# A change to a kernel

A Trainium2 kernel in raw Bass. Each change is traced through the code before it is run; then its result is given, and at the end why.

## The inputs

From the reference program:

~~~python
kernel_name = 'mk_seq_preln_d1_jaxref_r8_d16aee'
_drawn_inputs = setup_inputs
def setup_inputs(seed: int=0):
    np.random.seed(seed)
    _w = jnp.asarray
    def _L0_attn_setup():
        import jax, jax.numpy as jnp
        import numpy as np
        LN_EPS = 1e-05
        def _phi(x):
            return jax.nn.elu(x) + 1.0
        key = jax.random.key(seed)
        ks = jax.random.split(key, 5)
        B, N, D = (4, 1024, 128)
        s = 1.0 / np.sqrt(D)
        return {'H': jax.random.normal(ks[0], (B, N, D), dtype=jnp.float32), 'W_qkv': jax.random.normal(ks[1], (3 * D, D), dtype=jnp.float32) * s, 'b_qkv': jax.random.normal(ks[2], (3 * D,), dtype=jnp.float32) * 0.01, 'W_proj': jax.random.normal(ks[3], (D, D), dtype=jnp.float32) * s, 'b_proj': jax.random.normal(ks[4], (D,), dtype=jnp.float32) * 0.01, 'gamma': jnp.ones((D,), dtype=jnp.float32), 'beta': jnp.zeros((D,), dtype=jnp.float32)}
    _L0_attn_in = _L0_attn_setup()
    def _L0_ffn_setup():
        import jax, jax.numpy as jnp
        import numpy as np
        D_MODEL = 128
        HIDDEN = 512
        N_EXPERTS = 8
        TOP_K = 2
        key = jax.random.key(seed)
        k_x, k_r, k_w1, k_w2 = jax.random.split(key, 4)
        x = jax.random.normal(k_x, (2, 128, D_MODEL), dtype=jnp.float32)
        Wr = jax.random.normal(k_r, (D_MODEL, N_EXPERTS), dtype=jnp.float32) * 0.02
        W1 = jax.random.normal(k_w1, (N_EXPERTS, D_MODEL, HIDDEN), dtype=jnp.float32) * 0.02
        W2 = jax.random.normal(k_w2, (N_EXPERTS, HIDDEN, D_MODEL), dtype=jnp.float32) * 0.02
        return {'x': x, 'Wr': Wr, 'W1': W1, 'W2': W2}
    _L0_ffn_in = _L0_ffn_setup()
    _d = {'L0_attn_H': _L0_attn_in['H'], 'L0_attn_W_qkv': _L0_attn_in['W_qkv'], 'L0_attn_b_qkv': _L0_attn_in['b_qkv'], 'L0_attn_W_proj': _L0_attn_in['W_proj'], 'L0_attn_b_proj': _L0_attn_in['b_proj'], 'L0_attn_gamma': _L0_attn_in['gamma'], 'L0_attn_beta': _L0_attn_in['beta'], 'L0_ffn_Wr': _L0_ffn_in['Wr'], 'L0_ffn_W1': _L0_ffn_in['W1'], 'L0_ffn_W2': _L0_ffn_in['W2']}
    _x0 = _d['L0_attn_H']
    _d['L0_attn_H'] = jax.random.normal(jax.random.fold_in(jax.random.key(seed), 1), (16, 256, 128), dtype=_x0.dtype)
    del _x0
    return _d
def setup_inputs(seed=0):
    import zlib
    import numpy as np
    out = dict(_drawn_inputs(seed))
    spreads = {'L0_attn_gamma': (1.0, 0.2), 'L0_attn_beta': (0.0, 0.1)}
    factors = {'L0_ffn_Wr': 4.756, 'L0_ffn_W1': 4.547, 'L0_ffn_W2': 4.492}
    for name, (base, spread) in spreads.items():
        noise = np.random.default_rng([zlib.crc32(name.encode()), seed]).standard_normal(out[name].shape)
        drawn = base * np.exp(spread * noise) if base else spread * noise
        out[name] = jnp.asarray(drawn.astype(out[name].dtype))
    for name, factor in factors.items():
        out[name] = (out[name] * factor).astype(out[name].dtype)
    return out
~~~

## The kernel

This version passes the check below. Parts that the changes do not touch are left out, as marked.

~~~python
from contextlib import ExitStack
import concourse.bass as bass
from concourse import mybir
ALU = mybir.AluOpType
ACT = mybir.ActivationFunctionType
AX = mybir.AxisListType
F32 = mybir.dt.float32
F16 = mybir.dt.float16
BF16 = mybir.dt.bfloat16
I32 = mybir.dt.int32
P = 128
LN_EPS = 1e-5
DEN_MIN = 1e-6
NEG_HUGE = -3.0e38
class Item:
    def __init__(self, unroll, j, c, j_min=0):
        self.unroll, self.j, self.c = unroll, j, c
        self.n = unroll * j + c
        self.least = unroll * (j if isinstance(j, int) else j_min) + c
    def slot(self, k):
        return self.c % k
    def round(self):
        return self.j + self.c // self.unroll
    def least_round(self):
        return self.least // self.unroll
def build(nc, x, wqkv_t, b_all, wproj_t, gamma, beta, w_router, w1, w2, out):
    D = wproj_t.shape[0]
    TOK = x.shape[0] * x.shape[1] * x.shape[2] // D
    E = w_router.shape[1]
    HID = w1.shape[1] // E
    HEADS = 16
    HD = D // HEADS
    CH = HID // P
    TB = 2
    SEQ = TB * P
    NB = TOK // SEQ
    VW = D + HEADS
    UB = 4
    PT = 2 * TB
    REGION = TOK + P
    ROW = D + 4
    MEAN, RSTD, GATE, TOKEN = D, D + 1, D + 2, D + 3
    NT = TOK // P + E - 1
    UT = 6
    LAG_B, LAG_T = 8, 5
    assert D == P and NB % UB == 0 and HID % P == 0
    R = SEQ // HEADS
    assert R == HEADS == 16
    rows_dram = nc.dram_tensor("expert_rows", [E * REGION, ROW], F32, kind="Internal").ap()
    with ExitStack() as ctx:
        def sb(name, shape, dt=F32):
            return ctx.enter_context(nc.sbuf_tensor(name, shape, dt))
        def ps(name, shape):
            return ctx.enter_context(nc.psum_tensor(name, shape, F32))
        def sem(name):
            return ctx.enter_context(nc.semaphore(name))
# ... lines 57 to 66 left out
        bias_f = sb("bias_f", [P, 5 * D])
        bias_mean = sb("bias_mean", [P, 1])
        bias_r = sb("bias_r", [P, 5 * D])
        bias_s = sb("bias_s", [P, 5 * D])
        bias3 = sb("bias3", [P, 5 * D], BF16)
        bias_h = sb("bias_h", [P, 5 * D], BF16)
# ... lines 73 to 75 left out
        before = sb("before", [P, P], F16)
# ... lines 77 to 79 left out
        neg_half = sb("neg_half", [P, 3, TB])
        first_key = sb("first_key", [P, PT, E])
        token_no = sb("token_no", [P, NB * TB], I32)
# ... lines 83 to 87 left out
        pad_rows = sb("pad_rows", [P, ROW])
        x_sb = sb("x_sb", [P, NB, SEQ])
        stat1 = sb("stat1", [P, 2, TB, 6])
        moments = sb("moments", [P, 2, 3, TB, 2])
# ... lines 92 to 103 left out
        den = sb("den", [P, 2, TB, HEADS])
        rden = sb("rden", [P, 2, TB, HEADS])
# ... lines 106 to 110 left out
        rows = sb("rows", [P, UB, TB, ROW])
        stat3 = sb("stat3", [P, 2, TB, 6])
        logits = sb("logits", [P, PT, E])
        top1 = sb("top1", [P, PT])
# ... lines 115 to 117 left out
        chosen = sb("chosen", [P, PT, E], F16)
        rest = sb("rest", [P, PT, E])
        top2 = sb("top2", [P, PT])
        diff = sb("diff", [P, PT])
        gap = sb("gap", [P, PT])
        exp_gap = sb("exp_gap", [P, PT])
        gate_den = sb("gate_den", [P, PT])
        n_chosen = sb("n_chosen", [P, E])
        seen = sb("seen", [P, E], F16)
        pos_sel = sb("pos_sel", [P, PT, E])
        pos = sb("pos", [P, 2, PT], I32)
# ... lines 129 to 156 left out
        num_ps = bank[5][:, 0:TB * VW].rearrange("p (t c) -> p t c", t=TB)
# ... lines 158 to 165 left out
        S = {n: sem(n) for n in (
# ... lines 167 to 181 left out
        x_in = [sem(f"x_in{c}") for c in range(4)]
        rows_free = [sem(f"rows_free{h}") for h in range(UB)]
        got_in = [sem(f"got_in{h}") for h in range(UT)]
        out_done = [sem(f"out_done{h}") for h in range(UT)]
        X_CHUNKS = [(0, 1), (1, 2), (2, 4), (4, NB)]
        def pass_1(eng, step):
            def peeled(s):
                def at(lag):
                    return Item(UB, (s - lag) // UB, (s - lag) % UB) if 0 <= s - lag < NB else None
                step(s, at)
            first = 2 * UB
            for s in range(first):
                peeled(s)
            with eng.Fori(first // UB, NB // UB) as j:
                for u in range(UB):
                    step(u, lambda lag: Item(UB, j, u - lag, first // UB))
            for s in range(NB, NB + LAG_B):
                peeled(s)
        def pass_2(eng, step):
            def peeled(s):
                def at(lag):
                    return Item(UT, (s - lag) // UT, (s - lag) % UT) if 0 <= s - lag < NT else None
                step(at)
# ... lines 205 to 212 left out
        def pair(b):
            return UB // 2 * b.j + b.c // 2
        def span(b1, b5, b6):
            there = [k for k, b in enumerate((b1, b5, b6)) if b is not None]
            return (there[0], there[-1] + 1) if there else (0, 0)
        def u_count(b1, b5, b6):
            return next(b.n + lag for b, lag in ((b1, 1), (b5, 5), (b6, 6)) if b is not None)
        def x_tile(b, t):
            return x_sb[:, bass.ds(b.n, 1), t * D:t * D + D].rearrange("p a d -> p (a d)")
# ... lines 222 to 224 left out
            def load_x(c):
                lo, hi = X_CHUNKS[c]
                sp.dma_start(x_sb[:, lo:hi, :], x[:, lo:hi, :]).then_inc(x_in[c], 16)
# ... lines 228 to 239 left out
            def step(at):
                t = at(0)
                if t is not None:
                    row = sp.value_load(tile_row[0:1, bass.ds(t.n, 1)], min_val=0, max_val=E * REGION - P)
                    if t.least >= UT:
                        sp.wait_ge(S["done_ready"], t.n - UT + 1)
                    sp.dma_start(got[:, t.slot(UT), :], rows_dram[bass.ds(row, P), :])\
                      .then_inc(got_in[t.slot(UT)], 16)
# ... lines 248 to 251 left out
        def _(pool):
# ... lines 253 to 270 left out
            for m, pat in parts:
                g.affine_select(out=m, in_=m, compare_op=ALU.is_ge, fill=0.0, base=HD - 1,
                                pattern=[[-a, n] for a, n in pat], channel_multiplier=-1)\
                 .then_inc(S["pool_const"], 1)
            def more_constants():
                g.memset(before[:, :], 1.0).then_inc(S["mask_step"], 1)
                g.memset(upto[:, :, :], 1.0).then_inc(S["mask_step"], 1)
                pool.wait_ge(S["mask_step"], 7)
                g.affine_select(out=before[:, :], in_=before[:, :], compare_op=ALU.is_gt, fill=0.0, base=0,
                                pattern=[[1, P]], channel_multiplier=-1)
                g.affine_select(out=upto[:, :, :], in_=upto[:, :, :], compare_op=ALU.is_ge, fill=0.0,
                                base=0, pattern=[[1, E], [-1, E]], channel_multiplier=0)
                g.iota(first_key[:, :, :], pattern=[[0, PT], [-1, E]], base=E, channel_multiplier=0,
                       allow_small_or_imprecise_dtypes=True)
                g.iota(seen[:, :], pattern=[[REGION // P, E]], base=1, channel_multiplier=0,
                       allow_small_or_imprecise_dtypes=True)
                g.iota(token_no[:, :].rearrange("p (b t) -> p b t", t=TB), pattern=[[SEQ, NB], [1, TB]],
                       base=0, channel_multiplier=TB)
                g.iota(region_base[:, :], pattern=[[REGION, E]], base=P, channel_multiplier=0,
                       allow_small_or_imprecise_dtypes=True)
                g.iota(step_128[:, :, :], pattern=[[0, E], [P, TOK // P]], base=0, channel_multiplier=0,
                       allow_small_or_imprecise_dtypes=True)
                g.iota(tile_no[:, :], pattern=[[1, NT]], base=0, channel_multiplier=0,
                       allow_small_or_imprecise_dtypes=True)
                g.iota(tile_end[:, :], pattern=[[P, NT]], base=P, channel_multiplier=0,
                       allow_small_or_imprecise_dtypes=True).then_inc(S["pool_const"], 1)
            def write_padding():
                each = E // UB
                for h in range(UB):
                    g.dma_start(rows_dram.rearrange("(e r) c -> r e c", e=E)[0:P, each * h:each * (h + 1)],
                                pad_rows[:, :].unsqueeze(1).to_broadcast([P, each, ROW]))\
                     .then_inc(rows_free[h], 16)
            def scatter(b, last, tile):
                g.indirect_dma_start(
                    out=rows_dram, in_=rows[:, (b.c - (not last)) % UB, tile, :],
                    out_offset=bass.IndirectOffsetOnAxis(
                        ap=pos[:, (b.c // 2) % 2, TB * last + tile:TB * last + tile + 1], axis=0),
                    in_offset=None, bounds_check=E * REGION - 1, oob_is_err=False)\
                 .then_inc(rows_free[(b.c - (not last)) % UB], 16)
            def step(u, at):
                b1, b2, b5, b6, b7, b8 = at(1), at(2), at(5), at(6), at(7), at(8)
                going = next(((b, last) for b, last in ((b7, 0), (b8, 1))
                              if b is not None and b.c % 2 == 1), None)
                if going:
                    if not going[1]:
                        pool.wait_ge(S["pos_done"], pair(b7) + 1)
                        pool.wait_ge(S["row_tail_done"], b7.n + 1)
                        pool.sem_inc(S["passed_gate"], 1)
                    scatter(*going, 0)
                    scatter(*going, 1)
                lo, hi = span(b1, b5, b6)
                if lo < hi:
                    pool.wait_ge(S["eps_added"], u_count(b1, b5, b6))
                    w = moments[:, u % 2, lo:hi, :, 1]
                    g.tensor_tensor(w, w, neg_half[:, lo:hi, :], ALU.pow).then_inc(S["rstd_done"], 1)
                if b1 is not None and b1.least == 0:
                    write_padding()
                    more_constants()
                if b2 is not None:
                    h = b2.slot(2)
                    if b2.least == 0:
                        pool.wait_ge(S["affine_in"], 32)
                    pool.wait_ge(S["xx_done"], b2.n + 1)
                    g.tensor_tensor(resid[:, b2.slot(UB), :, :], xx[:, h, :, :],
                                    beta_b[:, :].unsqueeze(1).to_broadcast([P, TB, D]), ALU.add)\
                     .then_inc(S["resid_done"], 1)
                if b6 is not None:
                    g.tensor_copy(rows[:, b6.slot(UB), :, TOKEN].bitcast(I32),
                                  token_no[:, bass.ds(TB * b6.n, TB)])
                    pool.wait_ge(S["rstd_done"], u_count(b1, b5, b6))
                    pool.sem_inc(S["passed_gate"], 1)
                    g.tensor_copy(rows[:, b6.slot(UB), :, MEAN:MEAN + 2], moments[:, u % 2, 2, :, :])\
                     .then_inc(S["row_tail_done"], 1)
            pass_1(pool, step)
            def step(at):
                t = at(5)
                if t is not None:
                    pool.wait_ge(S["done_ready"], t.n + 1)
                    pool.sem_inc(S["passed_gate"], 1)
                    g.indirect_dma_start(
                        out=out, out_offset=bass.IndirectOffsetOnAxis(
                            ap=done_token[:, t.slot(UT):t.slot(UT) + 1], axis=0),
                        in_=done[:, t.slot(UT), :], in_offset=None, bounds_check=TOK - 1, oob_is_err=False).then_inc(out_done[t.slot(UT)], 16)
            pass_2(pool, step)
        @block.tensor
        def _(pe):
            t_ = nc.tensor
            pe.wait_ge(S["pool_const"], 2)
            def step(u, at):
                b1, b2, b3, b4, b5, b6 = at(1), at(2), at(3), at(4), at(5), at(6)
                closes = b6 is not None and b6.c % 2 == 1
                n = pair(b6) if closes else None
                if b3 is not None:
                    h = b3.slot(2)
                    pe.wait_ge(S["phik_done"], b3.n + 1)
                    pe.wait_ge(S["v_done"], b3.n + 1)
                    if closes:
# ... lines 368 to 463 left out
            def step(at):
                t3, t4, t5 = at(3), at(4), at(5)
                if t3 is not None:
                    h = t3.slot(2)
                    pe.wait_ge(S["got_n_done"], t3.n + 1)
                    t_.transpose(got_ps[h], got_n[:, h, :], ident[:, :]).then_inc(S["got_in_ps"], 1)
                if t4 is not None:
                    h = t4.slot(2)
                    pe.wait_ge(S["got_T_done"], t4.n + 1)
                    pe.wait_ge(S["w1_tile_done"], t4.n + 1)
                    for c in range(CH):
                        mm = t_.matmul(hid_ps[h][:, c, :], w1_tile[:, h, P * c:P * c + P], got_T[:, h, :],
                                       start=True, stop=True)
                    mm.then_inc(S["hid_in_ps"], 1)
                if t5 is not None:
                    h = t5.slot(2)
                    expert = pe.value_load(tile_expert[0:1, bass.ds(t5.n, 1)], min_val=0, max_val=E - 1)
                    pe.wait_ge(S["hid_done"], t5.n + 1)
                    if t5.least >= 2:
                        pe.wait_ge(S["done_ready"], t5.n - 1)
                    for c in range(CH):
                        mm = t_.matmul(y_ps[h], hid[:, h, c, :], w2_sb[:, bass.ds(expert * HID + P * c, P)],
                                       start=c == 0, stop=c == CH - 1)
                    mm.then_inc(S["y_in_ps"], 1)
# ... lines 488 to 494 left out
            def step(u, at):
                b1, b2, b4, b5, b6 = at(1), at(2), at(4), at(5), at(6)
                if b2 is not None:
                    h = b2.slot(2)
                    for t in range(TB):
                        i = a.activation(xx[:, h, t, :], x_tile(b2, t), ACT.Identity,
                                         bias=nb1[:, h, t:t + 1], scale=rp1[:, h, t:t + 1])
                    i.then_inc(S["xx_done"], 1)
                if b2 is not None:
                    h = b2.slot(2)
                    act.wait_ge(S["kv_in_ps"], b2.n + 1)
                    a.copy(v_sb[:, h, :, 0:D], kv_ps[:, :, D:2 * D]).then_inc(S["v_done"], 1)
                if b4 is not None:
                    act.wait_ge(S["attnT_in_ps"], b4.n + 1)
                    a.copy(attnT[:, b4.slot(2), :], attnT_ps).then_inc(S["attnT_done"], 1)
                if b2 is not None:
                    h = b2.slot(2)
                    a.activation(exp_k[:, h, :, :], kv_ps[:, :, 0:D], ACT.Exp, bias=-1.0).then_inc(S["expk_done"], 1)
                    act.wait_ge(S["q_in_ps"], b2.n + 1)
                    a.activation(exp_q[:, h, :], q_ps, ACT.Exp, bias=-1.0).then_inc(S["expq_done"], 1)
                if b5 is not None:
                    act.wait_ge(S["x1T_in_ps"], b5.n + 1)
                    a.copy(x1T[:, b5.slot(2), :], x1T_ps).then_inc(S["x1T_done"], 1)
                if b1 is not None:
                    h = b1.slot(2)
                    act.wait_ge(S["nb1_done"], b1.n + 1)
                    for t in range(TB):
                        i = a.activation(xn[:, h, t, :], x_tile(b1, t), ACT.Identity,
                                         bias=nb1[:, h, t:t + 1], scale=moments[:, u % 2, 0, t, 1:2])
                    i.then_inc(S["xn_done"], 1)
                if b6 is not None and b6.c % 2 == 1:
                    act.wait_ge(S["gap_done"], pair(b6) + 1)
                    a.activation(exp_gap[:, :], gap[:, :], ACT.Exp).then_inc(S["exp_gap_done"], 1)
                if b4 is not None:
                    h = b4.slot(2)
                    act.wait_ge(S["proj_in_ps"], b4.n + 1)
                    for t in range(TB):
                        i = a.activation(squares[:, h, t, :], proj_ps[h][:, t, 0, :], ACT.Square, scale=D ** -0.5,
                                         accum_out=moments[:, (u + 1) % 2, 1, t, 1:2])
                    i.then_inc(S["moments2_done"], 1)
                if b1 is not None:
                    act.wait_ge(S["xnT_in_ps"], b1.n + 1)
                    a.copy(xnT[:, b1.slot(2), :], xnT_ps).then_inc(S["xnT_done"], 1)
            pass_1(act, step)
            def step(at):
                t3, t5 = at(3), at(5)
                if t5 is not None:
                    h = t5.slot(2)
                    act.wait_ge(S["hid_in_ps"], t5.n + 1)
                    a.activation(hid[:, h, :, :], hid_ps[h], ACT.Gelu).then_inc(S["hid_done"], 1)
                if t3 is not None:
                    h = t3.slot(2)
                    act.wait_ge(S["got_in_ps"], t3.n + 1)
                    a.copy(got_T[:, h, :], got_ps[h]).then_inc(S["got_T_done"], 1)
            pass_2(act, step)
        @block.vector
        def _(dve):
            v = nc.vector
            v.memset(bias3[:, :], 0.0).then_inc(S["bias_step"], 1)
            v.memset(ones_b[:, :], 1.0)
            v.memset(ones_h[:, :], 1.0)
            v.memset(v_sb[:, :, :, D:VW], 1.0)
            ROWS = slice(0, 65)
            def split_bias(lo, hi, name, at_step, ready, by):
                v.tensor_copy(bias3[0:1, lo:hi], bias_f[0:1, lo:hi])
                v.tensor_copy(bias_h[ROWS, lo:hi], bias_f[ROWS, lo:hi]).then_inc(S[name], 1)
                dve.wait_ge(S[name], at_step + 1)
                v.tensor_tensor(bias_r[ROWS, lo:hi], bias_f[ROWS, lo:hi], bias_h[ROWS, lo:hi], ALU.subtract)\
                 .then_inc(S[name], 1)
                dve.wait_ge(S[name], at_step + 2)
                v.tensor_copy(bias_m[64:65, lo:hi], bias_r[64:65, lo:hi]).then_inc(S[name], 1)
                v.tensor_copy(bias3[32:33, lo:hi], bias_r[32:33, lo:hi])
                dve.wait_ge(S[name], at_step + 3)
                v.tensor_tensor(bias_s[64:65, lo:hi], bias_r[64:65, lo:hi], bias_m[64:65, lo:hi], ALU.subtract)\
                 .then_inc(S[name], 1)
                dve.wait_ge(S[name], at_step + 4)
                v.tensor_copy(bias3[64:65, lo:hi], bias_s[64:65, lo:hi]).then_inc(S[ready], by)
            def prepare_biases():
                dve.wait_ge(S["bias_in"], 16)
                dve.wait_ge(S["bias_step"], 1)
                v.tensor_scalar_add(bias_f[ROWS, 0:2 * D], bias_f[ROWS, 0:2 * D], 1.0).then_inc(S["bias_step"], 1)
                dve.wait_ge(S["bias_step"], 2)
                split_bias(0, 3 * D, "bias_step", 2, "dve_const", 2)
            def prepare_projection():
                dve.wait_ge(S["affine_in"], 32)
                dve.wait_ge(S["weights_in"], 48)
                v.tensor_reduce(wproj_mean[:, :], wproj[:, :], AX.X, ALU.add)
                v.tensor_reduce(bias_mean[ROWS, :], bias_f[ROWS, 3 * D:4 * D], AX.X, ALU.add).then_inc(S["proj_step"], 1)
                dve.wait_ge(S["router_mean_in_ps"], 1)
                v.tensor_tensor(wr_c[:, :], wr[:, :], wr_mean_ps, ALU.subtract).then_inc(S["router_const"], 1)
                dve.wait_ge(S["proj_step"], 1)
                v.tensor_scalar_mul(wproj_mean[:, :], wproj_mean[:, :], 1.0 / D)
                v.tensor_scalar_mul(bias_mean[ROWS, :], bias_mean[ROWS, :], 1.0 / D).then_inc(S["proj_step"], 1)
                dve.wait_ge(S["proj_step"], 2)
                v.scalar_tensor_tensor(bias_f[ROWS, 4 * D:5 * D], bias_f[ROWS, 3 * D:4 * D],
                                       bias_mean[ROWS, 0:1], gamma_b[ROWS, :], ALU.subtract, ALU.mult)
                v.tensor_scalar(bias_f[ROWS, 3 * D:4 * D], bias_f[ROWS, 3 * D:4 * D],
                                bias_mean[ROWS, 0:1], None, ALU.subtract).then_inc(S["proj_step"], 1)
                v.tensor_scalar(wproj2[:, 0, :], wproj[:, :], wproj_mean[:, 0:1], None, ALU.subtract)
                v.scalar_tensor_tensor(wproj2[:, 1, :], wproj[:, :], wproj_mean[:, 0:1], gamma_b[:, :],
                                       ALU.subtract, ALU.mult).then_inc(S["proj_const"], 1)
                dve.wait_ge(S["proj_step"], 3)
                split_bias(3 * D, 5 * D, "proj_step", 3, "proj_const", 1)
            def stats(tag, b, out_stat, src):
                for t in range(TB):
                    i = v.bn_stats(out_stat[:, b.slot(2), t, :], src(t))
                i.then_inc(S[f"stats{tag}_done"], 1)
            def aggregate(tag, b, out_mv, stat):
                dve.wait_ge(S[f"stats{tag}_done"], b.n + 1)
                dve.sem_inc(S["passed_gate"], 1)
                for t in range(TB):
                    i = v.bn_aggr(out_mv(t), stat[:, b.slot(2), t, :])
                i.then_inc(S[f"moments{tag}_done"], 1)
            def per_expert(a):
                return a[:, :].unsqueeze(2).to_broadcast([P, PT, E])
            def step(u, at):
# ... lines 611 to 614 left out
                if closes:
                    dve.wait_ge(S["logits_in_ps"], b6.n + 1)
                    v.tensor_copy(logits[:, :, :], logit_ps).then_inc(S["logits_read"], 1)
                if closes:
                    dve.wait_ge(S["logits_read"], n + 1)
                    v.tensor_reduce(top1[:, :], logits[:, :, :], AX.X, ALU.max).then_inc(S["top1_done"], 1)
                lo, hi = span(b1, b5, b6)
                if lo < hi:
# ... lines 623 to 627 left out
                        dve.wait_ge(S["moments3_done"], b6.n + 1)
                    w = moments[:, u % 2, lo:hi, :, 1]
                    v.tensor_scalar_add(w, w, LN_EPS).then_inc(S["eps_added"], 1)
                if b4 is not None:
                    h = b4.slot(2)
                    dve.wait_ge(S["rden_done"], b4.n + 1)
                    v.tensor_tensor(attn[:, h, :, :].rearrange("p d (t g) -> p t g d", t=TB),
                                    num_ps[:, :, 0:D].rearrange("p t (g d) -> p t g d", g=HEADS),
                                    rden[:, h, :, :].unsqueeze(3).to_broadcast([P, TB, HEADS, HD]),
                                    ALU.mult).then_inc(S["attn_done"], 1)
                if b0 is not None:
                    if isinstance(b0.n, int):
                        for c, (first, _) in enumerate(X_CHUNKS):
                            if b0.n == first:
                                dve.wait_ge(x_in[c], 16)
                    stats(1, b0, stat1, lambda t: x_tile(b0, t))
                if closes:
                    dve.wait_ge(S["top1_done"], n + 1)
                    v.tensor_tensor(is_top[:, :, :], logits[:, :, :], per_expert(top1), ALU.is_equal)\
# ... lines 647 to 652 left out
                if closes:
                    if b6.least == 1:
                        dve.wait_ge(S["pool_const"], 5)
                    dve.wait_ge(S["is_top_done"], n + 1)
                    v.tensor_tensor(key[:, :, :], is_top[:, :, :], first_key[:, :, :], ALU.mult)\
                     .then_inc(S["key_done"], 1)
                if b3 is not None:
                    h = b3.slot(2)
                    if b3.least == 0:
                        dve.wait_ge(S["pool_const"], 4)
                    dve.wait_ge(S["sum_in_ps"], b3.n + 1)
                    v.tensor_tensor(kv_sb[:, h, :], sum_ps, head_mask[:, :], ALU.mult)\
                     .then_inc(S["kvsum_done"], 1)
                if closes:
                    dve.wait_ge(S["key_done"], n + 1)
                    v.tensor_reduce(top_key[:, :], key[:, :, :], AX.X, ALU.max).then_inc(S["top_key_done"], 1)
                if closes:
                    dve.wait_ge(S["top_key_done"], n + 1)
                    v.tensor_tensor(chosen[:, :, :], key[:, :, :], per_expert(top_key), ALU.is_equal)\
                     .then_inc(S["chosen_done"], 1)
                if b0 is not None:
                    aggregate(1, b0, lambda t: moments[:, (u + 1) % 2, 0, t, :], stat1)
                if b5 is not None:
                    dve.wait_ge(S["rstd_done"], u_count(b1, b5, b6))
                    dve.wait_ge(S["resid_done"], b5.n + 1)
                    dve.wait_ge(rows_free[b5.slot(UB)], 16 * (1 + TB * b5.round()))
                    for t in range(TB):
                        i = v.scalar_tensor_tensor(rows[:, b5.slot(UB), t, 0:D], proj_ps[b5.slot(2)][:, t, 1, :],
                                                   moments[:, u % 2, 1, t, 1:2], resid[:, b5.slot(UB), t, :],
                                                   ALU.mult, ALU.add)
                    i.then_inc(S["x1_done"], 1)
                if closes:
                    dve.wait_ge(S["chosen_done"], n + 1)
                    v.scalar_tensor_tensor(rest[:, :, :], chosen[:, :, :], NEG_HUGE, logits[:, :, :],
                                           ALU.mult, ALU.add).then_inc(S["rest_done"], 1)
                if closes:
                    v.tensor_reduce(n_chosen[:, :], chosen[:, :, :].rearrange("p t e -> p e t"), AX.X, ALU.add)\
                     .then_inc(S["n_chosen_done"], 1)
                if b1 is not None:
                    h = b1.slot(2)
                    dve.wait_ge(S["rstd_done"], u_count(b1, b5, b6))
                    v.scalar_tensor_tensor(nb1[:, h, :], moments[:, u % 2, 0, :, 0], -1.0,
                                           moments[:, u % 2, 0, :, 1], ALU.mult, ALU.mult)
                    v.tensor_scalar_add(rp1[:, h, :], moments[:, u % 2, 0, :, 1], 1.0).then_inc(S["nb1_done"], 1)
                if closes:
                    dve.wait_ge(S["rest_done"], n + 1)
                    v.tensor_reduce(top2[:, :], rest[:, :, :], AX.X, ALU.max).then_inc(S["top2_done"], 1)
                if closes:
                    dve.wait_ge(S["top2_done"], n + 1)
                    v.tensor_tensor(diff[:, :], top2[:, :], top1[:, :], ALU.subtract).then_inc(S["diff_done"], 1)
                if b2 is not None:
                    h = b2.slot(2)
                    dve.wait_ge(S["expk_done"], b2.n + 1)
                    v.scalar_tensor_tensor(phi_k[:, h, :, :], exp_k[:, h, :, :], 1.0, kv_ps[:, :, 0:D],
                                           ALU.min, ALU.max).then_inc(S["phik_done"], 1)
                if closes:
                    dve.wait_ge(S["row_tail_done"], b6.n + 1)
                    dve.wait_ge(S["diff_done"], n + 1)
                    v.tensor_tensor(gap[:, :].rearrange("p (b t) -> p b t", b=2),
                                    diff[:, :].rearrange("p (b t) -> p b t", b=2),
                                    rows[:, 2 * half:2 * half + 2, :, RSTD], ALU.mult).then_inc(S["gap_done"], 1)
                if b3 is not None:
                    h = b3.slot(2)
                    dve.wait_ge(S["num_in_ps"], b3.n + 1)
                    v.tensor_scalar_max(den[:, h, :, :], num_ps[:, :, D:VW], DEN_MIN).then_inc(S["den_done"], 1)
                if closes:
                    dve.wait_ge(S["ranks_in_ps"], n + 1)
                    v.tensor_tensor(pos_sel[:, :, :], rank_ps, chosen[:, :, :], ALU.mult)\
                     .then_inc(S["pos_sel_done"], 1)
                if closes:
                    dve.wait_ge(S["n_chosen_done"], n + 1)
                    v.tensor_tensor(seen[:, :], seen[:, :], n_chosen[:, :], ALU.add).then_inc(S["seen_done"], 1)
                if b2 is not None:
                    h = b2.slot(2)
                    dve.wait_ge(S["expq_done"], b2.n + 1)
                    v.scalar_tensor_tensor(phi_q[:, h, :].rearrange("p (c r) -> p r c", r=R),
                                           exp_q[:, h, :].rearrange("p (r c) -> p r c", r=R), 1.0,
                                           q_ps.rearrange("p (r c) -> p r c", r=R), ALU.min, ALU.max)\
                     .then_inc(S["phiq_done"], 1)
                if closes:
                    dve.wait_ge(S["pos_sel_done"], n + 1)
                    with nc.allow_low_precision("row numbers are whole and below 2^24"):
                        v.tensor_reduce(pos[:, half, :], pos_sel[:, :, :], AX.X, ALU.add)
                if b5 is not None:
                    dve.wait_ge(S["x1_done"], b5.n + 1)
                    stats(3, b5, stat3, lambda t: rows[:, b5.slot(UB), t, 0:D])
                if closes:
                    dve.wait_ge(S["exp_gap_done"], n + 1)
                    v.tensor_scalar_add(gate_den[:, :], exp_gap[:, :], 1.0).then_inc(S["gate_den_done"], 1)
                if b3 is not None:
                    h = b3.slot(2)
                    dve.wait_ge(S["den_done"], b3.n + 1)
                    v.reciprocal(rden[:, h, :, :], den[:, h, :, :]).then_inc(S["rden_done"], 1)
                if b5 is not None:
                    aggregate(3, b5, lambda t: moments[:, (u + 1) % 2, 2, t, :], stat3)
                if closes:
                    dve.wait_ge(S["gate_den_done"], n + 1)
                    v.reciprocal(rows[:, 2 * half:2 * half + 2, :, GATE],
                                 gate_den[:, :].rearrange("p (b t) -> p b t", b=2)).then_inc(S["pos_done"], 1)
                if b0 is not None and b0.least == 0:
                    prepare_biases()
                if b1 is not None and b1.least == 0:
                    prepare_projection()
            pass_1(dve, step)
            count = [0]
            def link(ins):
                count[0] += 1
                ins.then_inc(S["table_step"], 1)
                dve.wait_ge(S["table_step"], count[0])
# ... lines 762 to 784 left out
            def step(at):
                t2, t3, t5 = at(2), at(3), at(5)
                if t3 is not None:
                    h = t3.slot(2)
                    expert = dve.value_load(tile_expert[0:1, bass.ds(t3.n, 1)], min_val=0, max_val=E - 1)
                    if t3.least >= 2:
                        dve.wait_ge(S["hid_in_ps"], t3.n - 1)
                    v.tensor_copy(w1_tile[:, h, :], w1_sb[:, bass.ds(expert * HID, HID)])\
                     .then_inc(S["w1_tile_done"], 1)
                if t2 is not None:
                    h = t2.slot(2)
                    s = t2.slot(UT)
                    dve.wait_ge(got_in[s], 16 * (t2.round() + 1))
                    if t2.least >= 2:
                        dve.wait_ge(S["got_in_ps"], t2.n - 1)
                    v.tensor_scalar(got_n[:, h, :], got[:, s, 0:D], got[:, s, MEAN:MEAN + 1],
                                    got[:, s, RSTD:RSTD + 1], ALU.subtract, ALU.mult).then_inc(S["got_n_done"], 1)
                if t5 is not None:
                    h = t5.slot(2)
                    s = t5.slot(UT)
                    dve.wait_ge(S["y_in_ps"], t5.n + 1)
                    if t5.least >= UT:
                        dve.wait_ge(out_done[s], 16 * t5.round())
                    v.tensor_copy(done_token[:, s:s + 1], got[:, s, TOKEN:TOKEN + 1].bitcast(I32))
                    v.scalar_tensor_tensor(done[:, s, :], y_ps[h], got[:, s, GATE:GATE + 1], got[:, s, 0:D],
                                           ALU.mult, ALU.add).then_inc(S["done_ready"], 1)
            pass_2(dve, step)
def kernel(L0_attn_H, L0_attn_W_qkv, L0_attn_b_qkv, L0_attn_W_proj, L0_attn_b_proj, L0_attn_gamma,
# ... lines 813 to 816 left out
    H = np.asarray(L0_attn_H)
    B, N, D = H.shape
    W1, W2 = np.asarray(L0_ffn_W1), np.asarray(L0_ffn_W2)
    E, _, HID = W1.shape
# ... lines 821 to 837 left out
    args = [nc.dram_tensor(k, a.shape, F32, kind="ExternalInput").ap() for k, a in arrays.items()]
    args.append(nc.dram_tensor("out", [B * N, D], F32, kind="ExternalOutput").ap())
# ... lines 840 to 843 left out
~~~

## The check

Each version is built for the chip and then run in the instruction-level simulator with its race detector on. The run must end, and the outputs must be finite and agree with the reference within bounds. A version can fail by a data race, a semaphore race, a deadlock, NaN or inf, wrong values, a read of memory that it has not written, or a refusal by the build. The simulator fills memory that was never written with NaN and refuses most reads of bytes that still belong to an earlier tile. The race detector takes semaphore waits and drains, with what follows from them, as order. Queue order serves between TensorE's matmuls and transposes, except in the row-tile case below; on another engine it does not order a compute instruction's write after an earlier compute instruction's read, whatever the distance. It also counts as data races, when nothing orders them, two engines on one PSUM bank and 32-partition quadrant, reads included; two matmuls from different row tiles of one tiling mode into one bank and quadrant; and two Pool instructions in which different Q7 cores both read or both write the same 16 partitions, the cores being counted from each operand's start partition. A wait on an engine's compute instruction covers its earlier compute instructions. Most reads of SBUF or PSUM bytes last written under another tensor's name are refused, padding included.

## Change 1, to the kernel above

~~~diff
--- before.py
+++ after.py
@@ -294,12 +294,11 @@
                        allow_small_or_imprecise_dtypes=True)
                 g.iota(tile_end[:, :], pattern=[[P, NT]], base=P, channel_multiplier=0,
                        allow_small_or_imprecise_dtypes=True).then_inc(S["pool_const"], 1)
-            def write_padding():
+            def write_padding(h):
                 each = E // UB
-                for h in range(UB):
-                    g.dma_start(rows_dram.rearrange("(e r) c -> r e c", e=E)[0:P, each * h:each * (h + 1)],
-                                pad_rows[:, :].unsqueeze(1).to_broadcast([P, each, ROW]))\
-                     .then_inc(rows_free[h], 16)
+                g.dma_start(rows_dram.rearrange("(e r) c -> r e c", e=E)[0:P, each * h:each * (h + 1)],
+                            pad_rows[:, :].unsqueeze(1).to_broadcast([P, each, ROW]))\
+                 .then_inc(rows_free[h], 16)
             def scatter(b, last, tile):
                 g.indirect_dma_start(
                     out=rows_dram, in_=rows[:, (b.c - (not last)) % UB, tile, :],
@@ -309,6 +308,22 @@
                  .then_inc(rows_free[(b.c - (not last)) % UB], 16)
             def step(u, at):
                 b1, b2, b5, b6, b7, b8 = at(1), at(2), at(5), at(6), at(7), at(8)
+                lo, hi = span(b1, b5, b6)
+                if lo < hi:
+                    pool.wait_ge(S["eps_added"], u_count(b1, b5, b6))
+                    w = moments[:, u % 2, lo:hi, :, 1]
+                    g.tensor_tensor(w, w, neg_half[:, lo:hi, :], ALU.pow).then_inc(S["rstd_done"], 1)
+                if b1 is not None and b1.least < UB:
+                    write_padding(b1.least)
+                if b1 is not None and b1.least == UB:
+                    more_constants()
+                if b6 is not None:
+                    g.tensor_copy(rows[:, b6.slot(UB), :, TOKEN].bitcast(I32),
+                                  token_no[:, bass.ds(TB * b6.n, TB)])
+                    pool.wait_ge(S["rstd_done"], u_count(b1, b5, b6))
+                    pool.sem_inc(S["passed_gate"], 1)
+                    g.tensor_copy(rows[:, b6.slot(UB), :, MEAN:MEAN + 2], moments[:, u % 2, 2, :, :])\
+                     .then_inc(S["row_tail_done"], 1)
                 going = next(((b, last) for b, last in ((b7, 0), (b8, 1))
                               if b is not None and b.c % 2 == 1), None)
                 if going:
@@ -318,14 +333,6 @@
                         pool.sem_inc(S["passed_gate"], 1)
                     scatter(*going, 0)
                     scatter(*going, 1)
-                lo, hi = span(b1, b5, b6)
-                if lo < hi:
-                    pool.wait_ge(S["eps_added"], u_count(b1, b5, b6))
-                    w = moments[:, u % 2, lo:hi, :, 1]
-                    g.tensor_tensor(w, w, neg_half[:, lo:hi, :], ALU.pow).then_inc(S["rstd_done"], 1)
-                if b1 is not None and b1.least == 0:
-                    write_padding()
-                    more_constants()
                 if b2 is not None:
                     h = b2.slot(2)
                     if b2.least == 0:
@@ -334,13 +341,6 @@
                     g.tensor_tensor(resid[:, b2.slot(UB), :, :], xx[:, h, :, :],
                                     beta_b[:, :].unsqueeze(1).to_broadcast([P, TB, D]), ALU.add)\
                      .then_inc(S["resid_done"], 1)
-                if b6 is not None:
-                    g.tensor_copy(rows[:, b6.slot(UB), :, TOKEN].bitcast(I32),
-                                  token_no[:, bass.ds(TB * b6.n, TB)])
-                    pool.wait_ge(S["rstd_done"], u_count(b1, b5, b6))
-                    pool.sem_inc(S["passed_gate"], 1)
-                    g.tensor_copy(rows[:, b6.slot(UB), :, MEAN:MEAN + 2], moments[:, u % 2, 2, :, :])\
-                     .then_inc(S["row_tail_done"], 1)
             pass_1(pool, step)
             def step(at):
                 t = at(5)
@@ -555,18 +555,19 @@
             v.memset(ones_h[:, :], 1.0)
             v.memset(v_sb[:, :, :, D:VW], 1.0)
             ROWS = slice(0, 65)
-            def split_bias(lo, hi, name, at_step, ready, by):
-                v.tensor_copy(bias3[0:1, lo:hi], bias_f[0:1, lo:hi])
+            def split_high(lo, hi, name, at_step):
                 v.tensor_copy(bias_h[ROWS, lo:hi], bias_f[ROWS, lo:hi]).then_inc(S[name], 1)
                 dve.wait_ge(S[name], at_step + 1)
                 v.tensor_tensor(bias_r[ROWS, lo:hi], bias_f[ROWS, lo:hi], bias_h[ROWS, lo:hi], ALU.subtract)\
                  .then_inc(S[name], 1)
+            def split_low(lo, hi, name, at_step, ready, by):
                 dve.wait_ge(S[name], at_step + 2)
                 v.tensor_copy(bias_m[64:65, lo:hi], bias_r[64:65, lo:hi]).then_inc(S[name], 1)
-                v.tensor_copy(bias3[32:33, lo:hi], bias_r[32:33, lo:hi])
+                v.tensor_copy(bias3[0:1, lo:hi], bias_h[0:1, lo:hi])
                 dve.wait_ge(S[name], at_step + 3)
                 v.tensor_tensor(bias_s[64:65, lo:hi], bias_r[64:65, lo:hi], bias_m[64:65, lo:hi], ALU.subtract)\
                  .then_inc(S[name], 1)
+                v.tensor_copy(bias3[32:33, lo:hi], bias_r[32:33, lo:hi])
                 dve.wait_ge(S[name], at_step + 4)
                 v.tensor_copy(bias3[64:65, lo:hi], bias_s[64:65, lo:hi]).then_inc(S[ready], by)
             def prepare_biases():
@@ -574,7 +575,9 @@
                 dve.wait_ge(S["bias_step"], 1)
                 v.tensor_scalar_add(bias_f[ROWS, 0:2 * D], bias_f[ROWS, 0:2 * D], 1.0).then_inc(S["bias_step"], 1)
                 dve.wait_ge(S["bias_step"], 2)
-                split_bias(0, 3 * D, "bias_step", 2, "dve_const", 2)
+                split_high(0, 3 * D, "bias_step", 2)
+            def finish_biases():
+                split_low(0, 3 * D, "bias_step", 2, "dve_const", 2)
             def prepare_projection():
                 dve.wait_ge(S["affine_in"], 32)
                 dve.wait_ge(S["weights_in"], 48)
@@ -594,7 +597,8 @@
                 v.scalar_tensor_tensor(wproj2[:, 1, :], wproj[:, :], wproj_mean[:, 0:1], gamma_b[:, :],
                                        ALU.subtract, ALU.mult).then_inc(S["proj_const"], 1)
                 dve.wait_ge(S["proj_step"], 3)
-                split_bias(3 * D, 5 * D, "proj_step", 3, "proj_const", 1)
+                split_high(3 * D, 5 * D, "proj_step", 3)
+                split_low(3 * D, 5 * D, "proj_step", 3, "proj_const", 1)
             def stats(tag, b, out_stat, src):
                 for t in range(TB):
                     i = v.bn_stats(out_stat[:, b.slot(2), t, :], src(t))
@@ -628,6 +632,8 @@
                         dve.wait_ge(S["moments3_done"], b6.n + 1)
                     w = moments[:, u % 2, lo:hi, :, 1]
                     v.tensor_scalar_add(w, w, LN_EPS).then_inc(S["eps_added"], 1)
+                if b1 is not None and b1.least == 0:
+                    prepare_biases()
                 if b4 is not None:
                     h = b4.slot(2)
                     dve.wait_ge(S["rden_done"], b4.n + 1)
@@ -635,12 +641,6 @@
                                     num_ps[:, :, 0:D].rearrange("p t (g d) -> p t g d", g=HEADS),
                                     rden[:, h, :, :].unsqueeze(3).to_broadcast([P, TB, HEADS, HD]),
                                     ALU.mult).then_inc(S["attn_done"], 1)
-                if b0 is not None:
-                    if isinstance(b0.n, int):
-                        for c, (first, _) in enumerate(X_CHUNKS):
-                            if b0.n == first:
-                                dve.wait_ge(x_in[c], 16)
-                    stats(1, b0, stat1, lambda t: x_tile(b0, t))
                 if closes:
                     dve.wait_ge(S["top1_done"], n + 1)
                     v.tensor_tensor(is_top[:, :, :], logits[:, :, :], per_expert(top1), ALU.is_equal)\
@@ -666,12 +666,20 @@
                 if closes:
                     dve.wait_ge(S["key_done"], n + 1)
                     v.tensor_reduce(top_key[:, :], key[:, :, :], AX.X, ALU.max).then_inc(S["top_key_done"], 1)
+                if b0 is not None:
+                    if isinstance(b0.n, int):
+                        for c, (first, _) in enumerate(X_CHUNKS):
+                            if b0.n == first:
+                                dve.wait_ge(x_in[c], 16)
+                    stats(1, b0, stat1, lambda t: x_tile(b0, t))
                 if closes:
                     dve.wait_ge(S["top_key_done"], n + 1)
                     v.tensor_tensor(chosen[:, :, :], key[:, :, :], per_expert(top_key), ALU.is_equal)\
                      .then_inc(S["chosen_done"], 1)
-                if b0 is not None:
-                    aggregate(1, b0, lambda t: moments[:, (u + 1) % 2, 0, t, :], stat1)
+                if closes:
+                    dve.wait_ge(S["chosen_done"], n + 1)
+                    v.scalar_tensor_tensor(rest[:, :, :], chosen[:, :, :], NEG_HUGE, logits[:, :, :],
+                                           ALU.mult, ALU.add).then_inc(S["rest_done"], 1)
                 if b5 is not None:
                     dve.wait_ge(S["rstd_done"], u_count(b1, b5, b6))
                     dve.wait_ge(S["resid_done"], b5.n + 1)
@@ -681,40 +689,47 @@
                                                    moments[:, u % 2, 1, t, 1:2], resid[:, b5.slot(UB), t, :],
                                                    ALU.mult, ALU.add)
                     i.then_inc(S["x1_done"], 1)
-                if closes:
-                    dve.wait_ge(S["chosen_done"], n + 1)
-                    v.scalar_tensor_tensor(rest[:, :, :], chosen[:, :, :], NEG_HUGE, logits[:, :, :],
-                                           ALU.mult, ALU.add).then_inc(S["rest_done"], 1)
+                if b3 is not None:
+                    h = b3.slot(2)
+                    dve.wait_ge(S["num_in_ps"], b3.n + 1)
+                    v.tensor_scalar_max(den[:, h, :, :], num_ps[:, :, D:VW], DEN_MIN).then_inc(S["den_done"], 1)
+                if closes:
+                    dve.wait_ge(S["rest_done"], n + 1)
+                    v.tensor_reduce(top2[:, :], rest[:, :, :], AX.X, ALU.max).then_inc(S["top2_done"], 1)
                 if closes:
                     v.tensor_reduce(n_chosen[:, :], chosen[:, :, :].rearrange("p t e -> p e t"), AX.X, ALU.add)\
                      .then_inc(S["n_chosen_done"], 1)
+                if closes:
+                    dve.wait_ge(S["top2_done"], n + 1)
+                    v.tensor_tensor(diff[:, :], top2[:, :], top1[:, :], ALU.subtract).then_inc(S["diff_done"], 1)
+                if b0 is not None:
+                    aggregate(1, b0, lambda t: moments[:, (u + 1) % 2, 0, t, :], stat1)
                 if b1 is not None:
                     h = b1.slot(2)
                     dve.wait_ge(S["rstd_done"], u_count(b1, b5, b6))
                     v.scalar_tensor_tensor(nb1[:, h, :], moments[:, u % 2, 0, :, 0], -1.0,
                                            moments[:, u % 2, 0, :, 1], ALU.mult, ALU.mult)
                     v.tensor_scalar_add(rp1[:, h, :], moments[:, u % 2, 0, :, 1], 1.0).then_inc(S["nb1_done"], 1)
-                if closes:
-                    dve.wait_ge(S["rest_done"], n + 1)
-                    v.tensor_reduce(top2[:, :], rest[:, :, :], AX.X, ALU.max).then_inc(S["top2_done"], 1)
-                if closes:
-                    dve.wait_ge(S["top2_done"], n + 1)
-                    v.tensor_tensor(diff[:, :], top2[:, :], top1[:, :], ALU.subtract).then_inc(S["diff_done"], 1)
+                    if b1.least == 0:
+                        finish_biases()
+                if b5 is not None:
+                    dve.wait_ge(S["x1_done"], b5.n + 1)
+                    stats(3, b5, stat3, lambda t: rows[:, b5.slot(UB), t, 0:D])
+                if closes:
+                    dve.wait_ge(S["row_tail_done"], b6.n + 1)
+                    dve.wait_ge(S["diff_done"], n + 1)
+                    v.tensor_tensor(gap[:, :].rearrange("p (b t) -> p b t", b=2),
+                                    diff[:, :].rearrange("p (b t) -> p b t", b=2),
+                                    rows[:, 2 * half:2 * half + 2, :, RSTD], ALU.mult).then_inc(S["gap_done"], 1)
                 if b2 is not None:
                     h = b2.slot(2)
                     dve.wait_ge(S["expk_done"], b2.n + 1)
                     v.scalar_tensor_tensor(phi_k[:, h, :, :], exp_k[:, h, :, :], 1.0, kv_ps[:, :, 0:D],
                                            ALU.min, ALU.max).then_inc(S["phik_done"], 1)
-                if closes:
-                    dve.wait_ge(S["row_tail_done"], b6.n + 1)
-                    dve.wait_ge(S["diff_done"], n + 1)
-                    v.tensor_tensor(gap[:, :].rearrange("p (b t) -> p b t", b=2),
-                                    diff[:, :].rearrange("p (b t) -> p b t", b=2),
-                                    rows[:, 2 * half:2 * half + 2, :, RSTD], ALU.mult).then_inc(S["gap_done"], 1)
                 if b3 is not None:
                     h = b3.slot(2)
-                    dve.wait_ge(S["num_in_ps"], b3.n + 1)
-                    v.tensor_scalar_max(den[:, h, :, :], num_ps[:, :, D:VW], DEN_MIN).then_inc(S["den_done"], 1)
+                    dve.wait_ge(S["den_done"], b3.n + 1)
+                    v.reciprocal(rden[:, h, :, :], den[:, h, :, :]).then_inc(S["rden_done"], 1)
                 if closes:
                     dve.wait_ge(S["ranks_in_ps"], n + 1)
                     v.tensor_tensor(pos_sel[:, :, :], rank_ps, chosen[:, :, :], ALU.mult)\
@@ -722,6 +737,13 @@
                 if closes:
                     dve.wait_ge(S["n_chosen_done"], n + 1)
                     v.tensor_tensor(seen[:, :], seen[:, :], n_chosen[:, :], ALU.add).then_inc(S["seen_done"], 1)
+                if closes:
+                    dve.wait_ge(S["pos_sel_done"], n + 1)
+                    with nc.allow_low_precision("row numbers are whole and below 2^24"):
+                        v.tensor_reduce(pos[:, half, :], pos_sel[:, :, :], AX.X, ALU.add)
+                if closes:
+                    dve.wait_ge(S["exp_gap_done"], n + 1)
+                    v.tensor_scalar_add(gate_den[:, :], exp_gap[:, :], 1.0).then_inc(S["gate_den_done"], 1)
                 if b2 is not None:
                     h = b2.slot(2)
                     dve.wait_ge(S["expq_done"], b2.n + 1)
@@ -730,27 +752,11 @@
                                            q_ps.rearrange("p (r c) -> p r c", r=R), ALU.min, ALU.max)\
                      .then_inc(S["phiq_done"], 1)
                 if closes:
-                    dve.wait_ge(S["pos_sel_done"], n + 1)
-                    with nc.allow_low_precision("row numbers are whole and below 2^24"):
-                        v.tensor_reduce(pos[:, half, :], pos_sel[:, :, :], AX.X, ALU.add)
-                if b5 is not None:
-                    dve.wait_ge(S["x1_done"], b5.n + 1)
-                    stats(3, b5, stat3, lambda t: rows[:, b5.slot(UB), t, 0:D])
-                if closes:
-                    dve.wait_ge(S["exp_gap_done"], n + 1)
-                    v.tensor_scalar_add(gate_den[:, :], exp_gap[:, :], 1.0).then_inc(S["gate_den_done"], 1)
-                if b3 is not None:
-                    h = b3.slot(2)
-                    dve.wait_ge(S["den_done"], b3.n + 1)
-                    v.reciprocal(rden[:, h, :, :], den[:, h, :, :]).then_inc(S["rden_done"], 1)
-                if b5 is not None:
-                    aggregate(3, b5, lambda t: moments[:, (u + 1) % 2, 2, t, :], stat3)
-                if closes:
                     dve.wait_ge(S["gate_den_done"], n + 1)
                     v.reciprocal(rows[:, 2 * half:2 * half + 2, :, GATE],
                                  gate_den[:, :].rearrange("p (b t) -> p b t", b=2)).then_inc(S["pos_done"], 1)
-                if b0 is not None and b0.least == 0:
-                    prepare_biases()
+                if b5 is not None:
+                    aggregate(3, b5, lambda t: moments[:, (u + 1) % 2, 2, t, :], stat3)
                 if b1 is not None and b1.least == 0:
                     prepare_projection()
             pass_1(dve, step)
~~~

### Trace

1. The diff, in order.
- `write_padding(h)`: one padding DMA per call; `rows_dram`, `pad_rows`, `rows_free[h]`.
- Pool step: pow, padding, constants and the b6 copies now precede the scatters; `more_constants()` moves from s=1 to s=5. Touches `moments`, `rows`, `token_no`, `pool_const`, `mask_step`.
- `split_bias` becomes `split_high` and `split_low`; `bias3[0:1]` is now copied from `bias_h`, and the `bias3[32:33]` copy moves down.
- `prepare_biases` moves from the end of s=0 into s=1; `finish_biases` follows nb1; `prepare_projection` calls both halves.
- DVE step: stats 1, aggregate 1, rest, den, top2, n_chosen, diff, stats 3, gap, rden, pos, gate_den and aggregate 3 are reordered.

2. Padding. `b1.least < UB` holds at s=1..4, giving h=0..3 once each. In the loop j starts at 2, so `least` is 8+u-1, at least 7, and neither new branch runs there. DVE waits `rows_free[slot] >= 16*(1+2*round)`: item 0 (s=5) needs padding 0 from s=1, and item 3 (s=8) needs padding 3 from s=4. The counts match.
Do the first scatters meet an unfinished padding DMA? Scatters start at s=8 after `pos_done` 1, which DVE raises in s=7 after waiting on `rows_free[0..2]`; padding 3 was no more covered at that point before. Row numbers start from `seen` with base 1 and step REGION//P over P partitions, so they begin past the first 128 rows of a region. Padding covers rows 0 to 127, so the bytes are disjoint.

3. `pool_const`. DVE waits for 4 at s=3, now ahead of `more_constants`. Is the fourth increment inside it? It raises the semaphore once, on `tile_end`. DVE's wait for 5 at `b6.least == 1` is the one guarding `first_key`; for that to guard and still be reachable, four increments must precede it. The wait for 4 is therefore met without it. The wait for 5 falls at s=7, after Pool's s=5. The `before` and `seen` readers in the rank work depend on `chosen`, which follows that wait; the PE lines themselves are left out.

4. `token_no`. Its iota is now at s=5 and `g.tensor_copy(rows[...TOKEN]..., token_no[...])` reads it at s=6. Which wait orders them? Formerly the s=2 `rstd_done` covered the s=1 iotas, DVE waited on it, and a later `eps_added` brought the order back to Pool. Now the s=5 pow precedes the iotas, so `eps_added` 6 covers nothing after that pow. `xx_done` 4 comes from ACT with no link to the iotas. The `rstd_done` wait in b6 stands after the TOKEN copy. So no semaphore chain covers this read after write.
What remains is Pool order. Between them stand four iotas (`region_base`, `step_128`, `tile_no`, `tile_end`), the resid add and the s=6 pow: six Pool instructions. Both operands start at partition 0 and span 128, so each core reads only what it wrote. The Trainium skill says each Q7 core starts an instruction after finishing its share of the last, and that stale reads arise where a different core wrote. The hazard it names is absent. The stated queue-order exclusion concerns a write after a read, whereas this is a read after a write at a distance. It remains the riskiest access, since the detector's treatment is not spelled out in full.

5. Scatter order on Pool. Item m is scattered at step m+8 in both versions. At s=8 the scatter reads slot 0 while b6 copies into slot 2. Does the TOKEN copy for item n overwrite a scatter still reading item n-4? That scatter is at step n+4; DVE at n+5 waits `rows_free`, then raises `eps_added` at n+6, and Pool waits on it before the copy. Closed.
For deadlock: the scatter at step t waits on `pos_done` from DVE step t-1 and on `row_tail_done` from Pool step t-1. The Pool pow at t needs DVE's `eps_added` at t, which DVE reaches after waiting at t-1 on the scatter of t-2. No cycle.

6. Biases. `bias_step`: memset 1, add 2, `bias_h` 3, `bias_r` 4, `bias_m` 5, `bias_s` 6; the waits 3, 4, 5, 6 agree. `proj_step` goes 3 to 7 likewise. `bias3[0:1]` from `bias_h` gives the same BF16 rounding as from `bias_f`, and `bias_h` row 0 is covered by the wait at_step+1. The 32:33 copy reads `bias_r` after at_step+2 and precedes the instruction raising `ready`. Single-input copies start at partitions 0, 32 and 64, and the two-input subtracts start input and output alike.
In s=1 DVE waits on Pool's pow and on `x_in` before `finish_biases`, nothing from PE, so `dve_const` arrives. `prepare_projection` still comes last in s=1, after `bias_in`.

7. DVE reorder, reads after writes. rest waits `chosen_done`; n_chosen stands after that wait; top2 waits `rest_done`; diff `top2_done`; gap `diff_done`; pos `pos_sel_done`; gate_den `exp_gap_done`; rden `den_done`; stats 3 `x1_done`. All waits moved with their blocks.

8. DVE reorder, writes after reads. `gate_den` is next written two steps later; aggregate 3 now follows its reciprocal, and the next step's `moments3_done` wait covers it. `n_chosen` is rewritten after `gate_den_done`, which covers the seen add. `stat1` is rewritten after eps has waited on `moments1_done`. `moments[(u+1)%2,0]` is written later than before, and `moments2_done` covers ACT's xn of the previous step from s=5 on. `pos` halves return after four steps, past the `rows_free` waits of items 2n+4 and 2n+5.

9. Early den. It now waits `num_in_ps` before nb1, phi_k and gap. The printed needs of num, `phik_done` and `v_done` of b3 with `kvsum_done`, come from the previous step or earlier in this one. Whether PE places xnT of b1 before num stands in lines 368 to 463, left out. ACT's v, exp_k and exp_q do not wait on nb1 of this step.

10. Weighing: counts agree, buffers are kept apart, and no cycle shows in the printed lines. The riskiest access is the `token_no` read at s=6, resting on same-core Pool order across six instructions; next is the hidden PE order against den. The forecast is a pass, with a data race as the main alternative.

Verdict before the run: it passes the check (chance of passing: 57 in 100).

### Result

The version failed with a data race.

~~~text
RaceCondition: Single-core race (core 0)
READ(token_no) without proper synchronization with prior op WRITE(token_no) which is Pool instruction #35, but this READ is only synchronized with Pool instructions through #30.
Prior Instruction I-481 :  PL Iota out=[dt.int32@token_no_set:[[32, 128], [1, 32]]] pattern=[[256, 16], [1, 2]] base=0 channel_multiplier=2 
Current Instruction I-490 :  PL TensorCopy out=[dt.int32@rows_set+131:[[1056, 128], [132, 2]]] in=[dt.int32@token_no_set:[[32, 128], [1, 2]]] 
~~~

## Trying a fix

Step 4 found this unordered `token_no` read. Pool #35 is the iota; #30 fits the `upto` memset covered by `mask_step` 7. The copy needs a wait covering #35. The existing `rstd_done` wait, counting the s=6 pow issued after the iotas, supplies it when placed first.

~~~diff
--- before.py
+++ after.py
@@ -319,8 +319,8 @@
                     more_constants()
                 if b6 is not None:
+                    pool.wait_ge(S["rstd_done"], u_count(b1, b5, b6))
+                    pool.sem_inc(S["passed_gate"], 1)
                     g.tensor_copy(rows[:, b6.slot(UB), :, TOKEN].bitcast(I32),
                                   token_no[:, bass.ds(TB * b6.n, TB)])
-                    pool.wait_ge(S["rstd_done"], u_count(b1, b5, b6))
-                    pool.sem_inc(S["passed_gate"], 1)
                     g.tensor_copy(rows[:, b6.slot(UB), :, MEAN:MEAN + 2], moments[:, u % 2, 2, :, :])\
                      .then_inc(S["row_tail_done"], 1)
~~~

At s=6 the `rstd_done` wait needs that step's pow, which follows every iota on Pool, so its completion covers #35 before `token_no` is read. No count changes, and `row_tail_done` still follows both copies. The wait depends only on an earlier Pool instruction, so it adds no cycle. The remaining risk is a second fault from the reordered Vector step, chiefly the early den read of `num_ps` against PE lines left out. Chance of passing: 77 in 100.

The patched version passed the check.

The run confirms that the race is gone and that the reordered Vector step hid no second fault in the check; the patched version was not run on a chip. The patch cures the fault with a real completion wait. It gives up the overlap of the TOKEN copy with the pow, in each step that has b6. Issuing the iotas before the s=5 pow is another place to mend, not tried.

## Why change 1 failed

The rule comes from the check: semaphore waits and drains, with what follows from them, give order, and between compute instructions queue order serves only for TensorE's matmuls and transposes, except in the row-tile case. The run confirms it for a Pool read after a write.

Before the change the iotas stood in s=1. The s=2 pow raised `rstd_done` 2 after them, DVE waited on it for nb1, and `eps_added` 3 carried that order back to Pool, well before s=6.

Harm on a chip is not settled (not run). Both operands start at partition 0, so each core reads its own partitions, and the Trainium skill names stale reads between Pool instructions where a different core wrote.

The trace in hindsight. Step 4 found the exact pair and rightly wrote that "no semaphore chain covers this read after write", and step 10 then let it pass on "same-core Pool order across six instructions". Step 4 read the sentence on a write after a read as the deciding exclusion. Between compute instructions the check grants queue order to TensorE's alone, so a Pool read of this kind with no wait behind it already fails, and the six instructions between did not help. Step 4 also let a chip argument about Q7 cores answer a question about the detector.

Step 8 is incomplete: it covers ACT's xn read of `moments` only "from s=5 on" and leaves the opening steps open. The check found nothing there. Step 9's doubt about den did not come true either: the patched version keeps that order and passes.

To carry over. When Pool constants are produced later than before, find for each first reader on Pool itself a semaphore wait that covers the producing instruction; order through another engine that an earlier placement gave may now stop short of it.
